# Rescheduling the table look-ups, first and second top layers and their evacuations inside the per-tile gram loop

A Trainium2 kernel in raw Bass, reviewed for correctness before it was run.

## The reference

~~~python
import numpy as np
import jax
import jax.numpy as jnp
def _softmax(x, axis=-1):
    return jax.nn.softmax(x, axis=axis)
def _gelu(x):
    return jax.nn.gelu(x, approximate=True)
def _silu(x):
    return jax.nn.silu(x)
def _sigmoid(x):
    return jax.nn.sigmoid(x)
def _layernorm(x, axis=-1, eps=1e-05):
    m = jnp.mean(x, axis=axis, keepdims=True)
    v = jnp.var(x, axis=axis, keepdims=True)
    return (x - m) / jnp.sqrt(v + eps)
def _scatter_add(tgt, idx, src, axis=0):
    return tgt.at[idx].add(src)
def _segment_sum(src, seg, n):
    return jax.ops.segment_sum(src, seg, n)
kernel_name = 'mk_dlrm_tower_d1_rec_r8_b9d384'
def setup_inputs(seed: int=0):
    np.random.seed(seed)
    _w = jnp.asarray
    def _rec_inputs():
        import jax
        import jax.numpy as jnp
        _tk = jax.random.key(seed)
        dense_ctx = jax.random.normal(jax.random.fold_in(_tk, 190), (2048, 16), jnp.float32)
        ids = jnp.stack([jax.random.randint(jax.random.fold_in(_tk, 200 + f), (2048,), 0, v, jnp.int32) for f, v in enumerate([1250, 12500, 1000, 1250, 1000, 1000, 1000, 1250, 1000, 1000, 1250, 1250, 12500, 12500, 1000, 12500, 12500, 1250, 1000, 12500, 1250, 12500, 12500, 1250, 1000, 1250, 1000, 1000, 1250, 1000, 1000, 1250])], axis=1)
        tbl_0 = 0.05 * jax.random.normal(jax.random.fold_in(_tk, 500 + 0), (1250, 256), jnp.float32)
        tbl_1 = 0.05 * jax.random.normal(jax.random.fold_in(_tk, 500 + 1), (12500, 256), jnp.float32)
        tbl_2 = 0.05 * jax.random.normal(jax.random.fold_in(_tk, 500 + 2), (1000, 256), jnp.float32)
        tbl_3 = 0.05 * jax.random.normal(jax.random.fold_in(_tk, 500 + 3), (1250, 256), jnp.float32)
        tbl_4 = 0.05 * jax.random.normal(jax.random.fold_in(_tk, 500 + 4), (1000, 256), jnp.float32)
        tbl_5 = 0.05 * jax.random.normal(jax.random.fold_in(_tk, 500 + 5), (1000, 256), jnp.float32)
        tbl_6 = 0.05 * jax.random.normal(jax.random.fold_in(_tk, 500 + 6), (1000, 256), jnp.float32)
        tbl_7 = 0.05 * jax.random.normal(jax.random.fold_in(_tk, 500 + 7), (1250, 256), jnp.float32)
        tbl_8 = 0.05 * jax.random.normal(jax.random.fold_in(_tk, 500 + 8), (1000, 256), jnp.float32)
        tbl_9 = 0.05 * jax.random.normal(jax.random.fold_in(_tk, 500 + 9), (1000, 256), jnp.float32)
        tbl_10 = 0.05 * jax.random.normal(jax.random.fold_in(_tk, 500 + 10), (1250, 256), jnp.float32)
        tbl_11 = 0.05 * jax.random.normal(jax.random.fold_in(_tk, 500 + 11), (1250, 256), jnp.float32)
        tbl_12 = 0.05 * jax.random.normal(jax.random.fold_in(_tk, 500 + 12), (12500, 256), jnp.float32)
        tbl_13 = 0.05 * jax.random.normal(jax.random.fold_in(_tk, 500 + 13), (12500, 256), jnp.float32)
        tbl_14 = 0.05 * jax.random.normal(jax.random.fold_in(_tk, 500 + 14), (1000, 256), jnp.float32)
        tbl_15 = 0.05 * jax.random.normal(jax.random.fold_in(_tk, 500 + 15), (12500, 256), jnp.float32)
        tbl_16 = 0.05 * jax.random.normal(jax.random.fold_in(_tk, 500 + 16), (12500, 256), jnp.float32)
        tbl_17 = 0.05 * jax.random.normal(jax.random.fold_in(_tk, 500 + 17), (1250, 256), jnp.float32)
        tbl_18 = 0.05 * jax.random.normal(jax.random.fold_in(_tk, 500 + 18), (1000, 256), jnp.float32)
        tbl_19 = 0.05 * jax.random.normal(jax.random.fold_in(_tk, 500 + 19), (12500, 256), jnp.float32)
        tbl_20 = 0.05 * jax.random.normal(jax.random.fold_in(_tk, 500 + 20), (1250, 256), jnp.float32)
        tbl_21 = 0.05 * jax.random.normal(jax.random.fold_in(_tk, 500 + 21), (12500, 256), jnp.float32)
        tbl_22 = 0.05 * jax.random.normal(jax.random.fold_in(_tk, 500 + 22), (12500, 256), jnp.float32)
        tbl_23 = 0.05 * jax.random.normal(jax.random.fold_in(_tk, 500 + 23), (1250, 256), jnp.float32)
        tbl_24 = 0.05 * jax.random.normal(jax.random.fold_in(_tk, 500 + 24), (1000, 256), jnp.float32)
        tbl_25 = 0.05 * jax.random.normal(jax.random.fold_in(_tk, 500 + 25), (1250, 256), jnp.float32)
        tbl_26 = 0.05 * jax.random.normal(jax.random.fold_in(_tk, 500 + 26), (1000, 256), jnp.float32)
        tbl_27 = 0.05 * jax.random.normal(jax.random.fold_in(_tk, 500 + 27), (1000, 256), jnp.float32)
        tbl_28 = 0.05 * jax.random.normal(jax.random.fold_in(_tk, 500 + 28), (1250, 256), jnp.float32)
        tbl_29 = 0.05 * jax.random.normal(jax.random.fold_in(_tk, 500 + 29), (1000, 256), jnp.float32)
        tbl_30 = 0.05 * jax.random.normal(jax.random.fold_in(_tk, 500 + 30), (1000, 256), jnp.float32)
        tbl_31 = 0.05 * jax.random.normal(jax.random.fold_in(_tk, 500 + 31), (1250, 256), jnp.float32)
        _rk = jax.random.fold_in(_tk, 7)
        W_top1 = 0.0441942 * jax.random.normal(jax.random.fold_in(_tk, 801), (512, 512), jnp.float32)
        W_top2 = 0.0441942 * jax.random.normal(jax.random.fold_in(_tk, 802), (512, 256), jnp.float32)
        W_top3 = 0.0625 * jax.random.normal(jax.random.fold_in(_tk, 803), (256, 1), jnp.float32)
        b_top1 = jnp.zeros((512,), jnp.float32)
        b_top2 = jnp.zeros((256,), jnp.float32)
        return (dense_ctx, ids, tbl_0, tbl_1, tbl_2, tbl_3, tbl_4, tbl_5, tbl_6, tbl_7, tbl_8, tbl_9, tbl_10, tbl_11, tbl_12, tbl_13, tbl_14, tbl_15, tbl_16, tbl_17, tbl_18, tbl_19, tbl_20, tbl_21, tbl_22, tbl_23, tbl_24, tbl_25, tbl_26, tbl_27, tbl_28, tbl_29, tbl_30, tbl_31, W_top1, b_top1, W_top2, b_top2, W_top3)
    dense_ctx, ids, tbl_0, tbl_1, tbl_2, tbl_3, tbl_4, tbl_5, tbl_6, tbl_7, tbl_8, tbl_9, tbl_10, tbl_11, tbl_12, tbl_13, tbl_14, tbl_15, tbl_16, tbl_17, tbl_18, tbl_19, tbl_20, tbl_21, tbl_22, tbl_23, tbl_24, tbl_25, tbl_26, tbl_27, tbl_28, tbl_29, tbl_30, tbl_31, W_top1, b_top1, W_top2, b_top2, W_top3 = _rec_inputs()
    def _L0_rec_setup():
        import jax, jax.numpy as jnp
        import numpy as np
        B, N, D = (1024, 32, 256)
        key = jax.random.key(seed)
        x = jax.random.normal(key, (B, N, D), dtype=jnp.float32)
        return {'x': x}
    _L0_rec_all = _L0_rec_setup()
    _L0_rec_in = {k: v for k, v in _L0_rec_all.items() if k in ()}
    del _L0_rec_all
    return {'dense_ctx': dense_ctx, 'ids': ids, 'tbl_0': tbl_0, 'tbl_1': tbl_1, 'tbl_2': tbl_2, 'tbl_3': tbl_3, 'tbl_4': tbl_4, 'tbl_5': tbl_5, 'tbl_6': tbl_6, 'tbl_7': tbl_7, 'tbl_8': tbl_8, 'tbl_9': tbl_9, 'tbl_10': tbl_10, 'tbl_11': tbl_11, 'tbl_12': tbl_12, 'tbl_13': tbl_13, 'tbl_14': tbl_14, 'tbl_15': tbl_15, 'tbl_16': tbl_16, 'tbl_17': tbl_17, 'tbl_18': tbl_18, 'tbl_19': tbl_19, 'tbl_20': tbl_20, 'tbl_21': tbl_21, 'tbl_22': tbl_22, 'tbl_23': tbl_23, 'tbl_24': tbl_24, 'tbl_25': tbl_25, 'tbl_26': tbl_26, 'tbl_27': tbl_27, 'tbl_28': tbl_28, 'tbl_29': tbl_29, 'tbl_30': tbl_30, 'tbl_31': tbl_31, 'W_top1': W_top1, 'b_top1': b_top1, 'W_top2': W_top2, 'b_top2': b_top2, 'W_top3': W_top3}
def reference(dense_ctx, ids, tbl_0, tbl_1, tbl_2, tbl_3, tbl_4, tbl_5, tbl_6, tbl_7, tbl_8, tbl_9, tbl_10, tbl_11, tbl_12, tbl_13, tbl_14, tbl_15, tbl_16, tbl_17, tbl_18, tbl_19, tbl_20, tbl_21, tbl_22, tbl_23, tbl_24, tbl_25, tbl_26, tbl_27, tbl_28, tbl_29, tbl_30, tbl_31, W_top1, b_top1, W_top2, b_top2, W_top3):
    import jax
    import jax.numpy as jnp
    def _L0_rec_ref(x):
        import jax, jax.numpy as jnp
        import numpy as np
        B, N, D = (1024, 32, 256)
        b, n, d = x.shape
        iu, ju = jnp.triu_indices(n, k=1)
        dots = jnp.einsum('bnd,bmd->bnm', x, x)
        return dots[:, iu, ju]
    e = jnp.stack([tbl_0[ids[:, 0]], tbl_1[ids[:, 1]], tbl_2[ids[:, 2]], tbl_3[ids[:, 3]], tbl_4[ids[:, 4]], tbl_5[ids[:, 5]], tbl_6[ids[:, 6]], tbl_7[ids[:, 7]], tbl_8[ids[:, 8]], tbl_9[ids[:, 9]], tbl_10[ids[:, 10]], tbl_11[ids[:, 11]], tbl_12[ids[:, 12]], tbl_13[ids[:, 13]], tbl_14[ids[:, 14]], tbl_15[ids[:, 15]], tbl_16[ids[:, 16]], tbl_17[ids[:, 17]], tbl_18[ids[:, 18]], tbl_19[ids[:, 19]], tbl_20[ids[:, 20]], tbl_21[ids[:, 21]], tbl_22[ids[:, 22]], tbl_23[ids[:, 23]], tbl_24[ids[:, 24]], tbl_25[ids[:, 25]], tbl_26[ids[:, 26]], tbl_27[ids[:, 27]], tbl_28[ids[:, 28]], tbl_29[ids[:, 29]], tbl_30[ids[:, 30]], tbl_31[ids[:, 31]]], axis=1)
    z = _L0_rec_ref(e)
    z = z.reshape(z.shape[0], -1)
    h = jnp.concatenate([z, dense_ctx], axis=1)
    h = jnp.maximum(h @ W_top1 + b_top1, 0.0)
    h = jnp.maximum(h @ W_top2 + b_top2, 0.0)
    y = h @ W_top3
    return y
_drawn_inputs = setup_inputs
def setup_inputs(seed=0):
    import zlib
    import numpy as np
    out = dict(_drawn_inputs(seed))
    spreads = {'b_top1': (0.0, 0.1), 'b_top2': (0.0, 0.1)}
    factors = {}
    for name, (base, spread) in spreads.items():
        noise = np.random.default_rng([zlib.crc32(name.encode()), seed]).standard_normal(out[name].shape)
        drawn = base * np.exp(spread * noise) if base else spread * noise
        out[name] = jnp.asarray(drawn.astype(out[name].dtype))
    for name, factor in factors.items():
        out[name] = (out[name] * factor).astype(out[name].dtype)
    return out
~~~

## The kernel before

This version passed the check below.

~~~python
from contextlib import ExitStack
import numpy as np
import concourse.bass as bass
import concourse.mybir as mybir
FIELDS = 32
D = 256
P = 128
BATCH = 2048
CONTEXT = 16
HALF = FIELDS // 2
PAIRS = FIELDS * (FIELDS - 1) // 2
CYCLIC = FIELDS * (HALF - 1)
HIDDEN1 = 512
HIDDEN2 = 256
SMALL_ROWS = 1000
EVEN_FIELDS = [2, 4, 5]
ODD_FIELDS = [6, 8, 9]
SMALL_FIELDS = EVEN_FIELDS + ODD_FIELDS
SMALL = len(SMALL_FIELDS)
SLOTS = SMALL_FIELDS + [f for f in range(FIELDS) if f not in SMALL_FIELDS]
TILES = BATCH // P
def pair_order():
    upper = np.zeros((FIELDS, FIELDS), np.int64)
    rows, cols = np.triu_indices(FIELDS, k=1)
    upper[rows, cols] = upper[cols, rows] = np.arange(PAIRS)
    upper = upper[np.ix_(SLOTS, SLOTS)]
    order = [upper[i, (i + k) % FIELDS] for i in range(FIELDS) for k in range(1, HALF)]
    order += [upper[i, i + HALF] for i in range(HALF)]
    order += list(range(PAIRS, PAIRS + CONTEXT))
    return np.array(order)
def dlrm_tower(nc, dense_ctx, ids, small_ids, tables, w1, b1, w2, b2, w3, out):
    fp32 = mybir.dt.float32
    fp32r = mybir.dt.float32r
    int32 = mybir.dt.int32
    ALU = mybir.AluOpType
    ACT = mybir.ActivationFunctionType
    CHUNKS = D // P
    QUADS = P // FIELDS
    GROUPS = P // QUADS
    FEATURES = PAIRS + CONTEXT
    COLS = FIELDS - 1
    KC = FEATURES // P
    M1 = HIDDEN1 // P
    ZROW = FIELDS + HALF
    SUB = 8
    SP = SMALL_ROWS // SUB
    SP_WIDE = SP // 16 * 16
    EVENS = len(EVEN_FIELDS)
    PAIRED = [list(range(f, min(f + 2, FIELDS))) for f in range(SMALL, FIELDS, 2)]
    ODD_PAIRED = [list(range(f, min(f + 2, SMALL))) for f in range(EVENS, SMALL, 2)]
    UNITS = [(0, unit) for unit in PAIRED + ODD_PAIRED]
    BEGIN = [0, len(UNITS)]
    for later in range(1, TILES):
        UNITS += [(later, unit) for unit in PAIRED]
        BEGIN.append(len(UNITS))
    PLACES = 9
    ACT_UNITS = [0, 1, 2, 6, 8, 10, 12]
    RING = 4
    LOOK_AFTER = [2, 5, 8, 11]
    SPLIT_AFTER = [0, 2, 5, 8]
    EARLY_AFTER = [3, 4, 5, 6]
    TURN_FEATURES_AFTER = 6
    LAYER1_AFTER = 9
    LAYER2_BEHIND = 5
    PARTS = 8
    GPP = GROUPS // PARTS
    BANK_GROUPS = GROUPS // 2
    HALVES = 2
    WIDE = 2 * COLS
    LAST_BANKS = 4
    LAST_GROUPS = GROUPS // LAST_BANKS
    AT_ONCE = 2
    STEPS = SUB // AT_ONCE
    IDS_RING = 3
    OUTS = 4 * CHUNKS
    LOOKUPS, FIRST = [], {}
    for step in range(-1, TILES):
        FIRST[step] = len(LOOKUPS)
        n = step + 1
        if step == -1:
            LOOKUPS += [(f, 0, 2) for f in range(EVENS)] + [(EVENS, 1, 2)]
        elif n < TILES and n % 2 == 0:
            LOOKUPS += [(f, n, 2) for f in range(EVENS)]
        elif n < TILES:
            LOOKUPS += [(f, n, min(2, TILES - n)) for f in range(EVENS + (n == 1), SMALL)]
    FIRST[TILES] = len(LOOKUPS)
    PRODUCTS = CHUNKS * SUB * 2
    ctx = ExitStack()
    with ctx:
        def sbuf(name, shape, dt=fp32):
            return ctx.enter_context(nc.sbuf_tensor(name, shape, dt))
        def psum(name, shape):
            return ctx.enter_context(nc.psum_tensor(name, shape, fp32))
        def sem(name):
            return ctx.enter_context(nc.semaphore(name))
        row_ids = sbuf("row_ids", [P, TILES, FIELDS], int32)
        ids_across = sbuf("ids_across", [P, IDS_RING, 2 * P], int32)
        row_numbers = sbuf("row_numbers", [SP, SUB], int32)
        sub_row = sbuf("sub_row", [SP, SUB])
        one_hot = [sbuf(f"one_hot{i}", [SP, SUB, 2 * P], fp32r) for i in range(2)]
        with nc.sbuf_tensor("landed", [SP, SMALL, SUB, 2, D], fp32) as landed:
            pass
        small = sbuf("small", [SP, SMALL, SUB, 2, D], fp32r)
        rows = sbuf("rows", [P, PLACES, 2, D])
        turned = sbuf("turned", [P, CHUNKS, P, FIELDS])
        ahead = sbuf("ahead", [P, SMALL, CHUNKS, 2 * P])
        products = sbuf("products", [P, COLS * (ZROW + 1)])
        area = sbuf("area", [P, SUB * D])
        w1_sb = sbuf("w1_sb", [P, KC, HIDDEN1])
        w2_sb = sbuf("w2_sb", [P, M1, HIDDEN2])
        w3_sb = sbuf("w3_sb", [P, HIDDEN2])
        b1_sb = sbuf("b1_sb", [P, M1])
        b2_sb = sbuf("b2_sb", [P, HIDDEN2])
        ident = sbuf("ident", [P, P])
        y_sb = sbuf("y_sb", [P, TILES])
        quad_ps = psum("quad_ps", [P, LAST_BANKS, 512])
        gram_ps = quad_ps[:, 0:2, :]
        turn_ps = [psum(f"turn_ps{i}", [P, 512]) for i in range(RING - 2)] + [quad_ps[:, b, :] for b in (2, 3)]
        look_ps = psum("look_ps", [P, 512])
        top_ps = psum("top_ps", [P, KC * P])
        features = area[:, 0:FEATURES]
        features_t = area[:, FEATURES:2 * FEATURES].rearrange("p (k s) -> p k s", k=KC)
        hidden1 = area[:, 2 * FEATURES:3 * FEATURES].rearrange("p (m s) -> p m s", m=M1)
        last_h1 = [top_ps, look_ps, turn_ps[0], turn_ps[1]]
        last_h2 = turn_ps[2]
        spare_ps = turn_ps[0]
        weighted = area[:, 3 * FEATURES:3 * FEATURES + HIDDEN2]
        y_rows = area[0:TILES, 0:P]
        high_ps = [bank[0:SP, 0:AT_ONCE * D].rearrange("p (r d) -> p r d", r=AT_ONCE)
                   for bank in (gram_ps[:, 1, :], top_ps)]
        square = products[:, 0:COLS * ZROW].rearrange("p (i j) -> p i j", j=ZROW)
        diagonal = products[:, :].rearrange("p (i k) -> p i k", k=ZROW + 1)
        row_ids_in = [sem(f"row_ids_in{i}") for i in range(2)]
        ids_across_in = [sem(f"ids_across_in{i}") for i in range(IDS_RING)]
        dense_in = sem("dense_in")
        weights_in = sem("weights_in")
        table_in = [sem(f"table_in{i}") for i in range(SMALL)]
        gathered = [sem(f"gathered{i}") for i in range(PLACES)]
        row_numbers_ready = sem("row_numbers_ready")
        ident_zero = sem("ident_zero")
        ident_ready = sem("ident_ready")
        sub_row_ready = sem("sub_row_ready")
        high_copied = sem("high_copied")
        low_parts = sem("low_parts")
        high_ready = sem("high_ready")
        one_hot_made = sem("one_hot_made")
        looked_up = sem("looked_up")
        look_kept = sem("look_kept")
        placed = sem("placed")
        turn_done = sem("turn_done")
        act_kept = sem("act_kept")
        dve_kept = sem("dve_kept")
        gram_done = sem("gram_done")
        last_gram_done = sem("last_gram_done")
        act_aligned = sem("act_aligned")
        dve_aligned = sem("dve_aligned")
        unfolded = sem("unfolded")
        last_wrapped = sem("last_wrapped")
        dve_picked = sem("dve_picked")
        wrapped = sem("wrapped")
        picked = sem("picked")
        ft_done = sem("ft_done")
        ft_kept = sem("ft_kept")
        h1_done = sem("h1_done")
        last_h1_done = sem("last_h1_done")
        h1_kept = sem("h1_kept")
        h2_done = sem("h2_done")
        h2_kept = sem("h2_kept")
        y_done = sem("y_done")
        y_turned = sem("y_turned")
        y_kept = sem("y_kept")
        y_out = sem("y_out")
        PICKS = 3
        LOADED = KC + 4
        def by_act(n):
            return n - BEGIN[UNITS[n][0]] in ACT_UNITS
        def n_act_kept(n):
            return sum(by_act(m) for m in range(n + 1))
        def n_dve_kept(n):
            return sum(not by_act(m) for m in range(n + 1))
        def n_gathered(n):
            return 16 * sum(len(UNITS[m][1]) for m in range(n % PLACES, n + 1, PLACES))
        def n_ids(n):
            return 16 * (n // IDS_RING + 1)
        block = ctx.enter_context(nc.Block())
        @block.sync
        def _(sp):
            def load_ids(n):
                f, t, tiles = LOOKUPS[n]
                if n >= IDS_RING:
                    sp.wait_ge(one_hot_made, n - IDS_RING + 1)
                sp.dma_start(ids_across[:, n % IDS_RING, 0:tiles * P],
                             small_ids[f, t * P:(t + tiles) * P].partition_broadcast(P),
                             ).then_inc(ids_across_in[n % IDS_RING], 16)
            def load_table(i):
                table = tables[i].rearrange("(p r) d -> p r d", r=SUB)
                sp.dma_start(landed[0:SP_WIDE, i, :, 1, :], table[0:SP_WIDE, :, :]).then_inc(table_in[i], 16)
                sp.dma_start(landed[SP_WIDE:SP, i, :, 1, :], table[SP_WIDE:SP, :, :]).then_inc(table_in[i], 16)
            def load_dense(t):
                if t > 0:
                    sp.wait_ge(ft_done, t)
                sp.dma_start(features[:, PAIRS:FEATURES], dense_ctx[t * P:(t + 1) * P, :]).then_inc(dense_in, 16)
            sp.dma_start(row_ids[:, 0, :], ids[:, 0, :]).then_inc(row_ids_in[0], 16)
            load_ids(0)
            load_table(0)
            load_ids(1)
            load_ids(2)
            load_table(1)
            sp.dma_start(row_ids[:, 1:TILES, :], ids[:, 1:TILES, :]).then_inc(row_ids_in[1], 16)
            load_ids(3)
            load_ids(4)
            for i in range(2, SMALL):
                load_table(i)
            load_dense(0)
            sp.dma_start(w2_sb[:, :, :], w2.rearrange("(k p) n -> p k n", p=P)).then_inc(weights_in, 16)
            sp.dma_start(w3_sb[:, :], w3.rearrange("n a -> (a n)").partition_broadcast(P)).then_inc(weights_in, 16)
            sp.dma_start(b1_sb[:, :], b1).then_inc(weights_in, 16)
            sp.dma_start(b2_sb[:, :], b2.partition_broadcast(P)).then_inc(weights_in, 16)
            for c in range(KC):
                sp.dma_start(w1_sb[:, c, :], w1[c * P:(c + 1) * P, :]).then_inc(weights_in, 16)
            load_ids(5)
            for t in range(TILES):
                if t + 2 in FIRST:
                    for n in range(FIRST[t + 1], FIRST[t + 2]):
                        load_ids(n)
                if t + 1 < TILES:
                    load_dense(t + 1)
            sp.wait_ge(y_kept, 1)
            sp.dma_start(out.rearrange("(t p) a -> t (p a)", p=P), y_rows).then_inc(y_out, 16)
            sp.wait_ge(y_out, 16)
        @block.gpsimd
        def _(pool):
            def gather(n):
                t, unit = UNITS[n]
                if n == 0 or n == BEGIN[1]:
                    pool.wait_ge(row_ids_in[t], 16)
                if n >= PLACES:
                    pool.wait_ge(turn_done, n - PLACES + 1)
                for j, f in enumerate(unit):
                    pool.indirect_dma_start(
                        out=rows[:, n % PLACES, j, :], out_offset=None, in_=tables[f],
                        in_offset=bass.IndirectOffsetOnAxis(ap=row_ids[:, t, f:f + 1], axis=0),
                    ).then_inc(gathered[n % PLACES], 16)
            pool.memset(ident[:, :], 0.0).then_inc(ident_zero, 1)
            pool.wait_ge(ident_zero, 1)
            pool.affine_select(out=ident[:, :], in_=ident[:, :], compare_op=ALU.not_equal, fill=1.0,
                               base=0, pattern=[[-1, P]], channel_multiplier=1).then_inc(ident_ready, 1)
            pool.iota(row_numbers[:, :], pattern=[[1, SUB]], base=0,
                      channel_multiplier=SUB).then_inc(row_numbers_ready, 1)
            for n in range(len(UNITS)):
                gather(n)
        @block.tensor
        def _(pe):
            def turn(n):
                _, unit = UNITS[n]
                pe.wait_ge(gathered[n % PLACES], n_gathered(n))
                if n >= RING:
                    if by_act(n - RING):
                        pe.wait_ge(act_kept, n_act_kept(n - RING))
                    else:
                        pe.wait_ge(dve_kept, n_dve_kept(n - RING))
                for c in range(CHUNKS):
                    for j in range(len(unit)):
                        at = (c * len(unit) + j) * P
                        last = pe.transpose(turn_ps[n % RING][:, at:at + P],
                                            rows[:, n % PLACES, j, c * P:(c + 1) * P], ident[:, :])
                last.then_inc(turn_done, 1)
            def look_up(n, first, end):
                f, _, tiles = LOOKUPS[n]
                width = tiles * P
                if first == 0:
                    pe.wait_ge(one_hot_made, n + 1)
                    if n < SMALL:
                        pe.wait_ge(low_parts, (f + 1) * STEPS)
                    if n > 0:
                        pe.wait_ge(look_kept, n)
                for k in range(first, end):
                    c, r, part = k // (2 * SUB), k // 2 % SUB, k % 2
                    last = pe.matmul(look_ps[:, c * width:(c + 1) * width],
                                     small[:, f, r, part, c * P:(c + 1) * P], one_hot[n % 2][:, r, 0:width],
                                     start=(r == 0 and part == 0), stop=(r == SUB - 1 and part == 1))
                if end == PRODUCTS:
                    last.then_inc(looked_up, 1)
            def gram(t, portion):
                if portion == 0:
                    pe.wait_ge(act_kept, n_act_kept(BEGIN[t + 1] - 1))
                    pe.wait_ge(dve_kept, n_dve_kept(BEGIN[t + 1] - 1))
                    pe.wait_ge(placed, 2 * t + 1)
                    if t > 0:
                        pe.wait_ge(unfolded, t)
                if t == 0 and portion == PARTS // 2:
                    pe.wait_ge(low_parts, SMALL * STEPS)
                for g in range(portion * GPP, (portion + 1) * GPP):
                    at = g % BANK_GROUPS * COLS
                    for c in range(CHUNKS):
                        for q in range(QUADS):
                            s = q * FIELDS + g
                            last = pe.matmul(gram_ps[q * FIELDS:(q + 1) * FIELDS, g // BANK_GROUPS, at:at + COLS],
                                             turned[:, c, s, :], turned[:, c, s, 0:COLS],
                                             start=(c == 0), stop=(c == CHUNKS - 1))
                if portion == PARTS - 1:
                    last.then_inc(gram_done, 1)
            def last_gram(portion):
                t = TILES - 1
                if portion == 0:
                    pe.wait_ge(act_kept, n_act_kept(BEGIN[t + 1] - 1))
                    pe.wait_ge(dve_kept, n_dve_kept(BEGIN[t + 1] - 1))
                    pe.wait_ge(placed, 2 * t + 1)
                    pe.wait_ge(unfolded, t)
                for g in range(portion * GPP, (portion + 1) * GPP):
                    at = g % LAST_GROUPS * WIDE
                    for c in range(CHUNKS):
                        for h in range(HALVES):
                            s = QUADS * g + 2 * h
                            pair = turned[:, c, s:s + 2, :]
                            last = pe.matmul(quad_ps[h * 2 * FIELDS:(h + 1) * 2 * FIELDS, g // LAST_GROUPS, at:at + WIDE],
                                             pair.rearrange("d s f -> d (s f)"), pair[:, :, 0:COLS], start=(c == 0), stop=(c == CHUNKS - 1))
                if (portion + 1) * GPP % LAST_GROUPS == 0:
                    last.then_inc(last_gram_done, 1)
            def turn_features(t):
                pe.wait_ge(picked, t * PICKS + 1)
                if t == TILES - 1:
                    pe.wait_ge(dve_picked, 1)
                if t > 0:
                    pe.wait_ge(y_done, t)
                for c in range(KC):
                    if c == KC - 1:
                        if t < TILES - 1:
                            pe.wait_ge(picked, (t + 1) * PICKS)
                        else:
                            pe.wait_ge(picked, t * PICKS + 2)
                            pe.wait_ge(dve_picked, 2)
                        pe.wait_ge(dense_in, (t + 1) * 16)
                    last = pe.transpose(top_ps[:, c * P:(c + 1) * P], features[:, c * P:(c + 1) * P], ident[:, :])
                last.then_inc(ft_done, 1)
            def layer1(t, m):
                if m == 0:
                    pe.wait_ge(ft_kept, t + 1)
                    if t == 0:
                        pe.wait_ge(weights_in, 16 * LOADED)
                bank = last_h1[m] if t == TILES - 1 else top_ps
                for c in range(KC):
                    last = pe.matmul(bank[:, m * P:(m + 1) * P], w1_sb[:, c, m * P:(m + 1) * P],
                                     features_t[:, c, :], start=(c == 0), stop=(c == KC - 1))
                if t == TILES - 1:
                    last.then_inc(last_h1_done, 1)
                elif m == M1 - 1:
                    last.then_inc(h1_done, 1)
            def layer2(t):
                if t < TILES - 1:
                    pe.wait_ge(h1_kept, (t + 1) * M1)
                for c in range(M1):
                    if t == TILES - 1:
                        pe.wait_ge(h1_kept, t * M1 + c + 1)
                    last = pe.matmul((last_h2 if t == TILES - 1 else top_ps)[:, 0:HIDDEN2], hidden1[:, c, :],
                                     w2_sb[:, c, :], start=(c == 0), stop=(c == M1 - 1))
                last.then_inc(h2_done, 1)
            def keep_running(times):
                for _ in range(times):
                    pe.matmul(spare_ps[:, :], ident[:, :], w1_sb[:, 0, :], start=True, stop=True)
            def turn_all(t):
                for i in range(len(EARLY_AFTER), BEGIN[t + 1] - BEGIN[t]):
                    turn(BEGIN[t] + i)
                    if i == TURN_FEATURES_AFTER:
                        turn_features(t - 1)
                    if t == TILES - 1 and LAYER1_AFTER <= i < LAYER1_AFTER + M1:
                        layer1(t - 1, i - LAYER1_AFTER)
            def look_between(t, k):
                made = FIRST[t + 1] - FIRST[t]
                for n in range(made):
                    begin, end = (n * (PARTS + 1) + made - 1) // made, ((n + 1) * (PARTS + 1) + made - 1) // made
                    if begin <= k < end:
                        look_up(FIRST[t] + n, PRODUCTS * (k - begin) // (end - begin),
                                PRODUCTS * (k + 1 - begin) // (end - begin))
            pe.wait_ge(ident_ready, 1)
            for i in range(BEGIN[1]):
                turn(i)
                if i in LOOK_AFTER:
                    look_up(LOOK_AFTER.index(i), 0, PRODUCTS)
            for t in range(TILES):
                if t > 0:
                    turn_all(t)
                for k in range(PARTS):
                    look_between(t, k)
                    if t < TILES - 1:
                        gram(t, k)
                    else:
                        last_gram(k)
                    if 0 < t < TILES - 1 and k < M1:
                        layer1(t - 1, k)
                    if t > 0 and k == (0 if t == TILES - 1 else LAYER2_BEHIND):
                        layer2(t - 1)
                    if k in EARLY_AFTER and t + 1 < TILES:
                        turn(BEGIN[t + 1] + EARLY_AFTER.index(k))
                look_between(t, PARTS)
            keep_running(2)
            turn_features(TILES - 1)
            for m in range(M1):
                layer1(TILES - 1, m)
            layer2(TILES - 1)
            pe.wait_ge(y_done, TILES)
            pe.transpose(top_ps[0:TILES, 0:P], y_sb[:, :], ident[:, :]).then_inc(y_turned, 1)
        @block.scalar
        def _(act):
            def keep_turned(n):
                t, unit = UNITS[n]
                act.wait_ge(turn_done, n + 1)
                if t > 0:
                    act.wait_ge(gram_done, t)
                f = unit[0]
                act.activation(turned[:, :, :, f:f + len(unit)],
                               turn_ps[n % RING][:, 0:CHUNKS * len(unit) * P].rearrange(
                                   "p (c f s) -> p c s f", c=CHUNKS, f=len(unit)), ACT.Copy).then_inc(act_kept, 1)
            def keep_looked_up(n):
                f, _, tiles = LOOKUPS[n]
                act.wait_ge(looked_up, n + 1)
                act.activation(ahead[:, f, :, 0:tiles * P],
                               look_ps[:, 0:CHUNKS * tiles * P].rearrange("p (c s) -> p c s", c=CHUNKS),
                               ACT.Copy).then_inc(look_kept, 1)
            def place(t):
                act.wait_ge(look_kept, FIRST[t] if t > 0 else EVENS)
                if t > 0:
                    act.wait_ge(gram_done, t)
                both = [(slice(0, EVENS), t % 2), (slice(EVENS, SMALL), 1 - t % 2)]
                for fs, half in both if t > 0 else both[:1]:
                    act.activation(turned[:, :, :, fs].rearrange("p c s f -> p f c s"),
                                   ahead[:, fs, :, half * P:(half + 1) * P], ACT.Copy).then_inc(placed, 1)
            def pick(t):
                act.wait_ge(unfolded, t + 1)
                act.activation(square[:, FIELDS - HALF + 1:COLS, FIELDS:ZROW],
                               square[:, FIELDS - HALF + 1:COLS, 0:HALF], ACT.Copy).then_inc(wrapped, 1)
                act.wait_ge(wrapped, t + 1)
                if t > 0:
                    act.wait_ge(ft_done, t)
                cyclic = features[:, 0:CYCLIC].rearrange("p (i k) -> p i k", i=FIELDS)
                act.activation(cyclic[:, 0:COLS, :], diagonal[:, 0:COLS, 1:HALF], ACT.Copy).then_inc(picked, 1)
                act.activation(cyclic[:, COLS, :], square[:, 0:HALF - 1, COLS], ACT.Copy).then_inc(picked, 1)
                act.activation(features[:, CYCLIC:PAIRS], diagonal[:, 0:HALF, HALF], ACT.Copy).then_inc(picked, 1)
            def align(b):
                act.wait_ge(last_gram_done, b + 1)
                both = quad_ps[:, b, 0:LAST_GROUPS * WIDE].rearrange("p (g h j) -> p h g j", h=2, j=COLS)
                for q in (1, 3):
                    at = slice(q * FIELDS, (q + 1) * FIELDS)
                    act.activation(both[at, 0, :, :], both[at, 1, :, :], ACT.Copy).then_inc(act_aligned, 1)
            def last_pick():
                act.wait_ge(unfolded, TILES)
                act.wait_ge(ft_done, TILES - 1)
                cyclic = features[:, 0:CYCLIC].rearrange("p (i k) -> p i k", i=FIELDS)
                act.activation(cyclic[:, 0:FIELDS - HALF + 1, :], diagonal[:, 0:FIELDS - HALF + 1, 1:HALF],
                               ACT.Copy).then_inc(picked, 1)
                act.activation(features[:, CYCLIC:PAIRS], diagonal[:, 0:HALF, HALF], ACT.Copy).then_inc(picked, 1)
            def keep_features(t):
                act.wait_ge(ft_done, t + 1)
                if t > 0:
                    act.wait_ge(h1_done, t)
                act.activation(features_t, top_ps[:, :].rearrange("p (k s) -> p k s", k=KC),
                               ACT.Copy).then_inc(ft_kept, 1)
            def keep_hidden1(t):
                if t < TILES - 1:
                    act.wait_ge(h1_done, t + 1)
                if t == 0:
                    act.wait_ge(weights_in, 16 * LOADED)
                else:
                    act.wait_ge(h2_done, t)
                for m in range(M1):
                    if t == TILES - 1:
                        act.wait_ge(last_h1_done, m + 1)
                    bank = last_h1[m] if t == TILES - 1 else top_ps
                    act.activation(hidden1[:, m, :], bank[:, m * P:(m + 1) * P], ACT.Relu,
                                   bias=b1_sb[:, m:m + 1]).then_inc(h1_kept, 1)
            def split_high(i):
                act.wait_ge(table_in[i], 32)
                act.activation(small[:, i, :, 0, :], landed[:, i, :, 1, :], ACT.Copy).then_inc(high_ready, 1)
                act.wait_ge(high_ready, i + 1)
                for k in range(STEPS):
                    n = i * STEPS + k
                    if n >= 2:
                        act.wait_ge(low_parts, n - 1)
                    act.activation(high_ps[n % 2], small[:, i, k * AT_ONCE:(k + 1) * AT_ONCE, 0, :],
                                   ACT.Copy).then_inc(high_copied, 1)
            for i in range(BEGIN[1]):
                if i in ACT_UNITS:
                    keep_turned(i)
                if i in SPLIT_AFTER:
                    split_high(SPLIT_AFTER.index(i))
                if i in LOOK_AFTER[:EVENS]:
                    keep_looked_up(LOOK_AFTER.index(i))
                if i == LOOK_AFTER[EVENS]:
                    place(0)
            keep_looked_up(EVENS)
            for i in range(len(SPLIT_AFTER), SMALL):
                split_high(i)
            for t in range(TILES):
                if t > 0:
                    for i in ACT_UNITS[:3]:
                        keep_turned(BEGIN[t] + i)
                    if FIRST[t] > FIRST[t - 1]:
                        keep_looked_up(FIRST[t] - 1)
                    pick(t - 1)
                    keep_turned(BEGIN[t] + ACT_UNITS[3])
                    keep_features(t - 1)
                    keep_turned(BEGIN[t] + ACT_UNITS[4])
                    place(t)
                    for i in ACT_UNITS[5:]:
                        keep_turned(BEGIN[t] + i)
                    if t == TILES - 1:
                        keep_hidden1(t - 1)
                for n in range(FIRST[t], FIRST[t + 1] - 1):
                    keep_looked_up(n)
                    if t > 0 and n == FIRST[t]:
                        keep_hidden1(t - 1)
            align(0)
            align(2)
            last_pick()
            keep_features(TILES - 1)
            keep_hidden1(TILES - 1)
            act.wait_ge(y_turned, 1)
            act.activation(y_rows, top_ps[0:TILES, 0:P], ACT.Copy).then_inc(y_kept, 1)
        @block.vector
        def _(dve):
            def keep_turned(n):
                t, unit = UNITS[n]
                dve.wait_ge(turn_done, n + 1)
                if t > 0:
                    dve.wait_ge(gram_done, t)
                f = unit[0]
                dve.tensor_copy(turned[:, :, :, f:f + len(unit)],
                                turn_ps[n % RING][:, 0:CHUNKS * len(unit) * P].rearrange(
                                    "p (c f s) -> p c s f", c=CHUNKS, f=len(unit))).then_inc(dve_kept, 1)
            def unfold(t):
                dve.wait_ge(gram_done, t + 1)
                if t > 0:
                    dve.wait_ge(picked, t * PICKS)
                grams = gram_ps[:, :, 0:BANK_GROUPS * COLS].rearrange("p b (g j) -> p j b g", j=COLS)
                dve.transpose(square[:, 0:COLS, 0:FIELDS], grams).then_inc(unfolded, 1)
            def align(b):
                dve.wait_ge(last_gram_done, b + 1)
                both = quad_ps[:, b, 0:LAST_GROUPS * WIDE].rearrange("p (g h j) -> p h g j", h=2, j=COLS)
                for q in (1, 3):
                    at = slice(q * FIELDS, (q + 1) * FIELDS)
                    dve.tensor_copy(both[at, 0, :, :], both[at, 1, :, :]).then_inc(dve_aligned, 1)
            def last_unfold():
                dve.wait_ge(picked, (TILES - 1) * PICKS)
                dve.wait_ge(act_aligned, 4)
                dve.wait_ge(dve_aligned, 4)
                grams = quad_ps[:, :, 0:LAST_GROUPS * WIDE].rearrange("p b (g h j) -> p h j b g", h=2, j=COLS)
                dve.transpose(square[:, 0:COLS, 0:FIELDS], grams[:, 0, :, :, :]).then_inc(unfolded, 1)
            def last_pick():
                dve.wait_ge(unfolded, TILES)
                dve.tensor_copy(square[:, FIELDS - HALF + 1:COLS, FIELDS:ZROW],
                                square[:, FIELDS - HALF + 1:COLS, 0:HALF]).then_inc(last_wrapped, 1)
                dve.wait_ge(last_wrapped, 1)
                dve.wait_ge(ft_done, TILES - 1)
                cyclic = features[:, 0:CYCLIC].rearrange("p (i k) -> p i k", i=FIELDS)
                dve.tensor_copy(cyclic[:, FIELDS - HALF + 1:COLS, :],
                                diagonal[:, FIELDS - HALF + 1:COLS, 1:HALF]).then_inc(dve_picked, 1)
                dve.tensor_copy(cyclic[:, COLS, :], square[:, 0:HALF - 1, COLS]).then_inc(dve_picked, 1)
            def last_layers(t):
                dve.wait_ge(h2_done, t + 1)
                if t == 0:
                    dve.wait_ge(weights_in, 16 * LOADED)
                else:
                    dve.wait_ge(y_done, t)
                bank = last_h2 if t == TILES - 1 else top_ps
                biased = bank[:, HIDDEN2:2 * HIDDEN2]
                dve.tensor_tensor(biased, bank[:, 0:HIDDEN2], b2_sb[:, :], ALU.add).then_inc(h2_kept, 1)
                dve.wait_ge(h2_kept, t + 1)
                dve.scalar_tensor_tensor(out=weighted, in0=biased, scalar=0.0, in1=w3_sb[:, :],
                                         op0=ALU.max, op1=ALU.mult, accum_out=y_sb[:, t:t + 1]).then_inc(y_done, 1)
            def split_low(i):
                for k in range(STEPS):
                    n, part = i * STEPS + k, slice(k * AT_ONCE, (k + 1) * AT_ONCE)
                    dve.wait_ge(high_copied, n + 1)
                    dve.tensor_tensor(small[:, i, part, 1, :], landed[:, i, part, 1, :], high_ps[n % 2],
                                             ALU.subtract).then_inc(low_parts, 1)
            def make_one_hot(n):
                _, _, tiles = LOOKUPS[n]
                width = tiles * P
                dve.wait_ge(ids_across_in[n % IDS_RING], n_ids(n))
                if n >= 2:
                    dve.wait_ge(looked_up, n - 1)
                for r in range(SUB):
                    last = dve.tensor_scalar(one_hot[n % 2][:, r, 0:width], ids_across[0:SP, n % IDS_RING, 0:width],
                                             sub_row[:, r:r + 1], None, ALU.is_equal)
                last.then_inc(one_hot_made, 1)
            dve.wait_ge(row_numbers_ready, 1)
            dve.tensor_copy(sub_row[:, :], row_numbers[:, :]).then_inc(sub_row_ready, 1)
            dve.wait_ge(sub_row_ready, 1)
            make_one_hot(0)
            make_one_hot(1)
            for i in range(BEGIN[1]):
                if i not in ACT_UNITS:
                    keep_turned(i)
                if i in SPLIT_AFTER:
                    split_low(SPLIT_AFTER.index(i))
                if i in LOOK_AFTER[:2]:
                    make_one_hot(LOOK_AFTER.index(i) + 2)
            make_one_hot(EVENS + 1)
            for i in range(len(SPLIT_AFTER), SMALL):
                split_low(i)
            for t in range(TILES):
                if t > 0:
                    unfold(t - 1)
                    for n in range(BEGIN[t], BEGIN[t + 1]):
                        if not by_act(n):
                            keep_turned(n)
                for k, n in enumerate(range(FIRST[t] + 1, FIRST[t + 1] + 1)):
                    if n < len(LOOKUPS):
                        make_one_hot(n)
                    if k == 1 and t > 0:
                        last_layers(t - 1)
                if t == TILES - 1:
                    last_layers(t - 1)
            align(1)
            align(3)
            last_unfold()
            last_pick()
            last_layers(TILES - 1)
def kernel(**inputs):
    import concourse.bacc as bacc
    from concourse.bass_utils import run_bass_kernel_spmd
    nc = bacc.Bacc("TRN2", target_bir_lowering=False, num_devices=1)
    laid = {name: np.ascontiguousarray(a) for name, a in inputs.items()}
    laid["W_top1"] = np.ascontiguousarray(laid["W_top1"][pair_order()])
    by_slot = laid["ids"][:, SLOTS]
    by_slot[-P:] = by_slot[-P:].reshape(P // FIELDS, FIELDS, -1).transpose(1, 0, 2).reshape(P, -1)
    laid["small_ids"] = np.ascontiguousarray(by_slot[:, :SMALL].T)
    laid["ids"] = np.ascontiguousarray(by_slot.reshape(TILES, P, FIELDS).transpose(1, 0, 2))
    laid["b_top1"] = np.ascontiguousarray(laid["b_top1"].reshape(-1, P).T)
    arrays, aps = {}, {}
    for name, a in laid.items():
        arrays[f"in_{name}"] = a
        aps[name] = nc.dram_tensor(f"in_{name}", a.shape, mybir.dt.from_np(a.dtype), kind="ExternalInput").ap()
    out = nc.dram_tensor("out_y", (BATCH, 1), mybir.dt.float32, kind="ExternalOutput").ap()
    dlrm_tower(nc, aps["dense_ctx"], aps["ids"], aps["small_ids"], [aps[f"tbl_{f}"] for f in SLOTS],
               aps["W_top1"], aps["b_top1"], aps["W_top2"], aps["b_top2"], aps["W_top3"], out)
    r = run_bass_kernel_spmd(nc, [arrays], core_ids=[0])
    return r.results[0]["out_y"]
~~~

## The change

Each tile's look-up matmuls for the small tables now run whole, one ahead of each of the first gram portions, instead of being cut into fractions spread over the loop. The previous tile's first layer moves to portions 3 to 6 and its second layer to portion 7. The scalar and vector engines follow: `keep_hidden1` comes after the two look-up evacuations, and `last_layers` after the last one-hot of the tile. This aims to give each producer more slack and keep the tensor engine from waiting in the middle of the loop.

~~~diff
--- before.py
+++ after.py
@@ -60,9 +60,10 @@
     SPLIT_AFTER = [0, 2, 5, 8]
     EARLY_AFTER = [3, 4, 5, 6]
     TURN_FEATURES_AFTER = 6
     LAYER1_AFTER = 9
-    LAYER2_BEHIND = 5
+    LAYER1_BEHIND = 3
+    LAYER2_BEHIND = 7
     PARTS = 8
     GPP = GROUPS // PARTS
     BANK_GROUPS = GROUPS // 2
     HALVES = 2
@@ -365,14 +366,10 @@
                         turn_features(t - 1)
                     if t == TILES - 1 and LAYER1_AFTER <= i < LAYER1_AFTER + M1:
                         layer1(t - 1, i - LAYER1_AFTER)
             def look_between(t, k):
-                made = FIRST[t + 1] - FIRST[t]
-                for n in range(made):
-                    begin, end = (n * (PARTS + 1) + made - 1) // made, ((n + 1) * (PARTS + 1) + made - 1) // made
-                    if begin <= k < end:
-                        look_up(FIRST[t] + n, PRODUCTS * (k - begin) // (end - begin),
-                                PRODUCTS * (k + 1 - begin) // (end - begin))
+                if k < FIRST[t + 1] - FIRST[t]:
+                    look_up(FIRST[t] + k, 0, PRODUCTS)
             pe.wait_ge(ident_ready, 1)
             for i in range(BEGIN[1]):
                 turn(i)
                 if i in LOOK_AFTER:
@@ -385,15 +382,14 @@
                     if t < TILES - 1:
                         gram(t, k)
                     else:
                         last_gram(k)
-                    if 0 < t < TILES - 1 and k < M1:
-                        layer1(t - 1, k)
+                    if 0 < t < TILES - 1 and LAYER1_BEHIND <= k < LAYER1_BEHIND + M1:
+                        layer1(t - 1, k - LAYER1_BEHIND)
                     if t > 0 and k == (0 if t == TILES - 1 else LAYER2_BEHIND):
                         layer2(t - 1)
                     if k in EARLY_AFTER and t + 1 < TILES:
                         turn(BEGIN[t + 1] + EARLY_AFTER.index(k))
-                look_between(t, PARTS)
             keep_running(2)
             turn_features(TILES - 1)
             for m in range(M1):
                 layer1(TILES - 1, m)
@@ -506,10 +502,10 @@
                     if t == TILES - 1:
                         keep_hidden1(t - 1)
                 for n in range(FIRST[t], FIRST[t + 1] - 1):
                     keep_looked_up(n)
-                    if t > 0 and n == FIRST[t]:
-                        keep_hidden1(t - 1)
+                if 0 < t < TILES - 1:
+                    keep_hidden1(t - 1)
             align(0)
             align(2)
             last_pick()
             keep_features(TILES - 1)
@@ -606,11 +602,9 @@
                             keep_turned(n)
                 for k, n in enumerate(range(FIRST[t] + 1, FIRST[t + 1] + 1)):
                     if n < len(LOOKUPS):
                         make_one_hot(n)
-                    if k == 1 and t > 0:
-                        last_layers(t - 1)
-                if t == TILES - 1:
+                if t > 0:
                     last_layers(t - 1)
             align(1)
             align(3)
             last_unfold()
~~~

## The check

The check is the build for the chip, then a run in the instruction-level simulator with its race detector on. The run must end, and the outputs must be finite and agree with the reference within bounds. The ways it can end:

A. it passes
B. a data race: two accesses to the same memory (SBUF, PSUM or DRAM) that nothing orders, a PSUM bank conflict among them
C. a semaphore race: a wait that different increments can meet, or an increment or clear that is not ordered with a wait and can change what the wait sees
D. deadlock or hang: instructions wait on each other for ever, whether the build finds the cycle, the simulator stops, or the run times out
E. NaN or inf turns up in an output or on the way
F. wrong values: finite, but they differ from the reference by more than the check allows
G. a read of memory that was never written or still holds another tile's data, or an access out of bounds
H. the build refuses the kernel: no space, an operand or instruction that the hardware rules do not allow, or a check of the builder such as low-precision accumulation
I. the chip stops the program with an error

## The review, before the run

**Counts.** `FIRST` is 4, 6, 9, …, 45, 48, 48 for steps 0 to 16. A tile therefore makes 2 look-ups (t=0), 3 (t=1..14) or 0 (t=15). `if k < FIRST[t + 1] - FIRST[t]` issues each exactly once, so dropping `look_between(t, PARTS)` loses nothing. `keep_hidden1(t-1)` runs once for t=1..14, and tile 14 keeps its own call at t=15. `last_layers(t-1)` runs once for t=1..15, plus the final call, so `y_done` reaches 16.

**Deadlock, t=0.**
- `look_up(4)` needs `one_hot_made` 5, `low_parts` 20 and `look_kept` 4. All come from ACT and DVE code ahead of their tile loops.
- `look_up(5)`, now at k=1, needs `low_parts` 24, `one_hot_made` 6 and `look_kept` 5. `split_high(5)` and `split_low(5)` precede `keep_looked_up(4)` and `make_one_hot(5)`, and none waits on a later PE step.

**Deadlock, t=1..14.**
- The third look-up at k=2 needs `look_kept` FIRST[t]+2. ACT does those two keeps before blocking in `keep_hidden1`.
- `keep_hidden1(t-1)` needs `h1_done` t, from k=6. `layer2(t-1)` at k=7 needs `h1_kept` 4t.
- `make_one_hot(FIRST[t]+3)` needs `looked_up` FIRST[t]+2, reached at k=1. Its ids load sits behind `load_dense(t)`, which needs `ft_done` t, already given in `turn_all(t)`.
- `last_layers(t-1)` then needs `h2_done` t, from k=7. The early turns at k=3..6 need only units of tile t that were kept before `gram(t,0)`. No cycle.

**`top_ps`.** The order is transpose, `ft_kept`, layer 1, `h1_done`, `h1_kept`, layer 2, `h2_done`, `y_done`, next transpose. Each step has its wait, including `pe.wait_ge(y_done, t)` in `turn_features`. The later positions lengthen occupancy without overlapping owners. Use of this bank as `high_ps[1]` ends at `low_parts` 24, which PE has seen by `gram(0,4)`.

**Other buffers.**
- `features_t`: `keep_features(t)` waits `h1_done` t, given by `layer1(t-1)`.
- `hidden1`: guarded by `h2_done`.
- `look_ps`: guarded by `look_kept`.
- `one_hot`: rewritten after `looked_up` n-1.
- `ids_across`: reloaded after `one_hot_made` n-2.
- `gram_ps`: guarded by `unfolded`.
- `weighted` and `biased`: guarded by `y_done`.

**Accumulation.** The two column groups of `look_ps` run one after the other, and layer 1's four groups do too. A later `start` clears only bits of finished sums, so values are unchanged. Shapes, dtypes and operands are unchanged as well.

**Least trusted: `ahead`.** For t > 0, `place(t)` on ACT reads half of each field.

Before, that look-up ended at k=2, after `gram(t,0)` had waited `placed` 2t+1, so `looked_up` carried the order. Now it ends before `gram(t,0)`. The last turn's wait covers only `keep_turned(8)`, which precedes `place(t)`. No semaphore links the read to the write any more.

What remains is ACT program order: `place(t)`, two `keep_turned` calls, then the write. The Trainium skill's PSUM page calls the ScalarE queue strict FIFO. A later instruction's writes should follow an earlier one's reads there. The hazard the skill's VectorE page measures is a read after a write, and `place` covers that direction with `act.wait_ge(look_kept, ...)`. Values are therefore safe in order. The open point is whether the detector accepts program order for a write after a read on one engine. A wait on `placed` in `keep_looked_up` would remove the doubt. The second and third look-ups of a tile still follow `gram(t,0)` and stay covered.

**Semaphores.** Every counter touched has one producing engine and only rises.

Chances: A 0.58, B 0.34, C 0.01, D 0.03, E 0.005, F 0.02, G 0.005, H 0.005, I 0.005.

Forecast: A.

## The result

The version failed with a data race.

~~~text
RaceCondition: Single-core race (core 0)
WRITE(ahead) without proper synchronization with prior op READ(ahead) which is Activation instruction #55, but this WRITE is only synchronized with Activation instructions through #54.
Prior Instruction I-9203 : ACT Activation wait:S[gram_done]>=1 out=[dt.float32@turned_set:[[8192, 128], [1, 3], [32, 256]]] in=[dt.float32@ahead_set+128:[[3072, 128], [256, 6], [1, 128]], 0, 1, 0] func=ActivationFunctionType.Copy  update:S[placed]++1
Current Instruction I-9212 : ACT Activation wait:S[looked_up]>=7 out=[dt.float32@ahead_set:[[3072, 128], [1, 512]]] in=[dt.float32@look_ps_set:[[512, 128], [1, 512]], 0, 1, 0] func=ActivationFunctionType.Copy  update:S[look_kept]++1
~~~

## The repair

A later version passed the same check. Against the failing version:

~~~diff
--- before.py
+++ after.py
@@ -501,6 +501,7 @@
                         keep_turned(BEGIN[t] + i)
                     if t == TILES - 1:
                         keep_hidden1(t - 1)
+                act.wait_ge(placed, 2 * t + 1)
                 for n in range(FIRST[t], FIRST[t + 1] - 1):
                     keep_looked_up(n)
                 if 0 < t < TILES - 1:
~~~

## Why

The fault is a write after a read on `ahead`, both on the scalar engine, which no semaphore orders any longer.

**The two instructions.** The wait `looked_up` >= 7 belongs to `keep_looked_up(6)`. `LOOKUPS` holds 4 entries for step -1 and 2 for step 0, so `FIRST[1]` is 6. Entry 6 is field 0, tiles 2 and 3. Its 512-element output at offset 0 is both halves of field 0. The prior read starts at +128 with six blocks of 128, step 256, and waits for `gram_done` >= 1. That is the first activation of `place(1)`: fields 0 to 2, both chunks, half 1. The shared bytes are half 1 of field 0.

**The numbers 54 and 55.**
- Before the tile loop, ACT issues 7 `keep_turned`, 6 × 5 in `split_high`, 4 `keep_looked_up` and one `place(0)`: 42.
- Trip t=0 adds `keep_looked_up(4)`: 43.
- Trip t=1 adds three `keep_turned` (46), `keep_looked_up(5)` (47), four in `pick(0)` (51), unit 6 (52), `keep_features(0)` (53) and unit 8 (54).
- The first activation of `place(1)` is then 55.

The last turn of tile 1 is unit 12. With `RING` = 4 it waits for the keep of unit 8, which is #54. PE then runs the whole of `look_up(6)`, so `looked_up` = 7 vouches for ACT only through #54. This matches the message.

**What the change removed.** In the old `look_between`, three look-ups shared nine steps, so the first took k = 0, 1 and 2. Its final matmul, which raises `looked_up`, came after `gram(1,0)`. That portion waits with `pe.wait_ge(placed, 2 * t + 1)`, so `looked_up` also proved that `place(1)` was complete. Now `look_up(FIRST[t] + k, 0, PRODUCTS)` at k = 0 raises it before `gram(t,0)`.

The same pattern stands in other trips. For odd t from 1 to 13, field 0 meets the first activation of `place(t)`. For even t from 2 to 12, field 3 meets the second. At t=14 the look-up covers one tile and writes half 0 only, while `place(14)` reads half 1 of that field. At t=0 the fields differ. The second and third look-ups of a tile come after `gram(t,0)` and stay ordered. The run reports only t=1; the other trips follow from the code.

**The repair.** The only added line is `act.wait_ge(placed, 2 * t + 1)` before the loop of `keep_looked_up`. `place(0)` raises `placed` once and each later `place` twice, so 2t+1 means that every read of `place(t)` is complete. It is a true completion wait on the read and restores the lost order; it does not merely hide the pair from the checker. It cannot block for ever, because ACT has already issued `place(t)` by then.

Everything else in the change stays in the version that passed: `LAYER1_BEHIND`, `LAYER2_BEHIND`, the whole look-ups, and the moved `keep_hidden1` and `last_layers`. None of these moves is a fault in itself; the early look-up only needed the missing wait.

The evidence does not settle whether the failing version would have given right values, since the run stopped at the race.

## On a chip

Harm on a chip is not shown and looks unlikely: both accesses are ACT activations, and at t=1 three other activations stand between them in the strict FIFO that the review cites. The Trainium skill's page "ScalarE: Activation LUTs" does say that back-to-back ACTIVATEs overlap by about 93 ns, but nothing shown measures a write after a read between two ACT instructions, and no run on a chip is shown, so the order is unproven.

## The review in hindsight

The review found the cause and chose another letter. It named `ahead`, the pair `place(t)` and `keep_looked_up(FIRST[t])`, the lost link through `placed`, and the last turn's wait that "covers only `keep_turned(8)`". It even proposed a wait on `placed`, which is the repair.

The step that went wrong is the weighing after "Values are therefore safe in order": 0.58 for A. That sentence is not shown false, but a statement about the engine's queue was allowed to outweigh a question about the check, which runs with the race detector on. The review wrote down that this was open and then leaned to A, with 0.34 left for B.

The code leaned the other way. The kernel often makes an engine wait on its own semaphore: `act.wait_ge(wrapped, t + 1)`, `act.wait_ge(high_ready, i + 1)`, `dve.wait_ge(h2_kept, t + 1)`. Those guard reads after writes, so they do not prove the rule for a write after a read. They do show that the kernel does not treat program order on one engine as enough for a read after a write. The passing version had also ordered this very pair by a semaphore, as the review itself traced. Once "No semaphore links the read to the write any more" was written, B was the better supported letter.

## What to carry to other kernels

When work on one engine moves earlier, list what its completion semaphore used to prove about other engines, because a wait passed on the way may have carried an order for a buffer that the moved code never names. Off the tensor engine, check each reuse of a buffer by waits and explicit drains alone, also where reader and writer sit on the same engine: the run above rejected a write after a read that had only program order. If the link is gone, wait before the new write on the reader's completion count, and work out that count per trip.
